# A change to a kernel

A Trainium2 kernel in raw Bass. Each change is traced through the code before it is run; then its result is given, and at the end why.

## The kernel

This version passes the check below. Parts that the changes do not touch are left out, as marked.

~~~python
from contextlib import ExitStack
import numpy as np
import concourse.bass as bass
from concourse import mybir
F32 = mybir.dt.float32
BF16 = mybir.dt.bfloat16
U32 = mybir.dt.uint32
I32 = mybir.dt.int32
U8 = mybir.dt.uint8
ALU = mybir.AluOpType
ACT = mybir.ActivationFunctionType
AX = mybir.AxisListType
B, S, D = 16, 128, 256
DC = D // 128
TOK = B * S
# ... lines 16 to 19 left out
        self.nc, self.dram = nc, dram
        self.turn_next = True
        def sb(name, shape, dt=F32):
            return ctx.enter_context(nc.sbuf_tensor(name, shape, dt))
        self.x = sb("x_tok", [128, B, D])
        self.xT = sb("x_chan", [128, DC, TOK])
        self.mem = sb("ctx_tok", [128, B, D])
        self.memT = sb("ctx_chan", [128, DC, TOK])
        self.ident = sb("ident", [128, 128])
        self.identb = sb("identb", [128, 128], BF16)
# ... lines 30 to 35 left out
        self.ps = ctx.enter_context(nc.psum_tensor("banks", [128, 8, 512], F32))
class Layer:
# ... lines 38 to 47 left out
    def sb(self, name, shape, dt=F32):
        return self.ctx.enter_context(self.nc.sbuf_tensor(f"{self.name}_{name}", shape, dt))
# ... lines 50 to 52 left out
    def sem_set(self, names):
        return {n: self.sem(n) for n in names.split()}
    def block(self):
        return self.ctx.enter_context(self.nc.Block())
def bc(ap, axis, n):
    ap = ap.unsqueeze(axis)
    return ap.broadcast_to([n if k == axis else m for k, m in enumerate(ap.shape)])
def pe_turn_x(pe, g, ready, turned, turned_out, first=0, stop=None):
    nc = g.nc
    for n in range(first, stop or TURNS) if g.turn_next else ():
        c, t0 = n % DC, n // DC * GROUP
        pe.wait_ge(ready, t0 + GROUP)
# ... lines 65 to 70 left out
def act_turn_x(act, g, turned, turned_out, first=0, stop=None):
# ... lines 72 to 78 left out
def dve_stats(v, g, t, added, ln_stats):
    v.wait_ge(*added)
    g.nc.vector.bn_stats(g.stats[:, t, :], g.x[:, t, :]).then_inc(ln_stats, 1)
def dve_norm(v, g, ln_stats, ln_mean, ln_sqrt, ln_out, have_stats=False):
    nc = g.nc
    for t in range(0 if have_stats else B):
        nc.vector.bn_stats(g.stats[:, t, :], g.x[:, t, :]).then_inc(ln_stats, 1)
    for t in range(B):
        v.wait_ge(ln_stats, t + 1)
# ... lines 88 to 90 left out
    v.wait_ge(ln_sqrt, 1)
    nc.vector.reciprocal(g.rstd[:], g.rstd[:]).then_inc(ln_mean, 1)
    v.wait_ge(ln_mean, B + 2)
    for t in range(B):
        nc.vector.tensor_scalar(g.x[:, t, :], g.x[:, t, :], g.moments[:, t, 0:1], g.rstd[:, t:t + 1],
                                ALU.subtract, ALU.mult).then_inc(ln_out, 1)
def act_norm(act, g, ln_mean, ln_sqrt):
    g.nc.scalar.activation(g.scratch[:], g.ones[:, 0:1], ACT.Sqrt)
    act.wait_ge(ln_mean, B + 1)
    g.nc.scalar.activation(g.rstd[:], g.rstd[:], ACT.Sqrt).then_inc(ln_sqrt, 1)
def load_shared(nc, g, wait_context):
    with Layer(nc, "load") as L:
        x_loaded, made, ready = L.sem("x_loaded"), L.sem("made"), L.sem("ready")
        turned, turned_out = L.sem("x_turned"), L.sem("x_turned_out")
        block = L.block()
        @block.sync
        def _(sp):
            sp.dma_start(g.x[:], g.dram["x"].rearrange("b s d -> s b d")).then_inc(x_loaded, 16)
            sp.dma_start(g.ident[:], g.dram["ident"]).then_inc(x_loaded, 16)
            sp.dma_start(g.mem[:], g.dram["ctx"].rearrange("b s d -> s b d")).then_inc(g.ctx_loaded, 16)
            sp.dma_start(g.memT[:], g.dram["ctxT"].rearrange("(c p) t -> p c t", p=128)).then_inc(g.ctx_loaded, 16)
# ... lines 112 to 117 left out
        def _(v):
            v.wait_ge(x_loaded, 32)
            nc.vector.tensor_copy(g.identb[:], g.ident[:]).then_inc(ready, B)
        @block.tensor
        def _(pe):
            pe_turn_x(pe, g, ready, turned, turned_out)
# ... lines 124 to 127 left out
    with Layer(nc, "store") as L:
        stored = L.sem("stored")
        block = L.block()
        @block.sync
        def _(sp):
            sp.dma_start(out.rearrange("b s d -> s b d"), g.x[:]).then_inc(stored, 16)
            sp.wait_ge(stored, 16)
HEADS, HD = 16, 16
PAIR = 2
def per_tile(L, name, shape, dt=F32):
    return [L.sb(f"{name}{t}", shape, dt) for t in range(PAIR)]
def by_head(banks):
    return banks.rearrange("p a (b n) -> p (a b) n", b=4)
def layer0_attention(nc, g):
    narrow_attention(nc, g, "l0a", rotary=True)
def layer3_attention(nc, g):
# ... lines 144 to 239 stand in the diff
        def _(v):
            V = nc.vector
# ... lines 242 to 306 stand in the diff
            dve_norm(v, g, s["ln_stats"], s["ln_mean"], s["ln_sqrt"], s["ln_out"], have_stats=True)
# ... lines 308 to 327 stand in the diff
                mm.then_inc(s["o_turned"], 1)
            def output(i):
                pe.wait_ge(s["o_out"], i + 1)
# ... lines 331 to 377 stand in the diff
def layer0_cross(nc, g):
    with Layer(nc, "l0x") as L:
        valid8 = L.sb("valid8", [128, B, 128], U8)
        valid = L.sb("valid", [128, B, 128])
        off = L.sb("off", [128, B, 128])
        sc = L.sb("sc", [128, B, 128])
        probs = L.sb("probs", [128, B, 128])
        probsT = L.sb("probsT", [128, B, 128])
        rowmax = L.sb("rowmax", [128, B])
        anyv = L.sb("anyv", [128, B])
        rsum = L.sb("rsum", [128, B])
        s = L.sem_set("loaded scores chain exped probs_turned probs_out read added "
                      "ln_stats ln_mean ln_sqrt ln_out x_turned x_turned_out")
        ps = g.ps
        block = L.block()
        @block.sync
        def _(sp):
            m = g.dram["mask"].rearrange("(a b) k -> a (b k)", a=1)
            sp.dma_start(valid8[:].rearrange("p b k -> p (b k)"), m.broadcast_to([128, B * 128])).then_inc(s["loaded"], 16)
        @block.tensor
        def _(pe):
            for i in range(B):
                for c in range(DC):
                    mm = nc.tensor.matmul(ps[:, 2 + i // 4, i % 4 * 128:(i % 4 + 1) * 128],
                                          g.xT[:, c, i * 128:(i + 1) * 128], g.memT[:, c, i * 128:(i + 1) * 128],
                                          start=c == 0, stop=c == 1)
            mm.then_inc(s["scores"], 1)
            pe.wait_ge(s["exped"], 1)
            for i in range(B):
                mm = nc.tensor.transpose(ps[:, 2 + i // 4, i % 4 * 128:(i % 4 + 1) * 128], probs[:, i, :], g.ident[:])
                if i % 4 == 3:
                    mm.then_inc(s["probs_turned"], 1)
            for i in range(B):
                n = i // 2
                if i % 4 == 0:
                    pe.wait_ge(s["probs_out"], i // 4 + 1)
                if i % 2 == 0 and n >= 4:
                    pe.wait_ge(s["added"], 2 * (n - 4) + 2)
                bank = (6, 7, 0, 1)[n % 4]
# ... lines 417 to 420 left out
        def _(v):
# ... lines 422 to 427 left out
            v.wait_ge(s["scores"], 1)
            nc.vector.tensor_tensor(sc[:], ps[:, 2:6, :].rearrange("p a (b n) -> p (a b) n", b=4), valid[:], ALU.mult).then_inc(s["chain"], 1)
            v.wait_ge(s["chain"], 4)
            nc.vector.tensor_tensor(sc[:], sc[:], off[:], ALU.add).then_inc(s["chain"], 1)
            v.wait_ge(s["chain"], 5)
            nc.vector.tensor_reduce(rowmax[:], sc[:], AX.X, ALU.max).then_inc(s["chain"], 1)
            v.wait_ge(s["chain"], 6)
            nc.vector.tensor_tensor(sc[:], sc[:], bc(rowmax[:], 2, 128), ALU.subtract).then_inc(s["chain"], 1)
            v.wait_ge(s["exped"], 1)
            nc.vector.tensor_reduce(rsum[:], probs[:], AX.X, ALU.add).then_inc(s["chain"], 1)
            v.wait_ge(s["chain"], 8)
            nc.vector.reciprocal(rsum[:], rsum[:]).then_inc(s["chain"], 1)
            v.wait_ge(s["chain"], 9)
            nc.vector.tensor_tensor(rsum[:], rsum[:], anyv[:], ALU.mult).then_inc(s["chain"], 1)
            v.wait_ge(s["chain"], 10)
            for i in range(B):
                v.wait_ge(s["read"], i // 2 * 2 + 2)
                bank = (6, 7, 0, 1)[i // 2 % 4]
# ... lines 446 to 450 left out
        def _(act):
            act.wait_ge(s["chain"], 7)
            nc.scalar.activation(probs[:], sc[:], ACT.Exp, scale=D ** -0.5).then_inc(s["exped"], 1)
            for n in range(4):
                act.wait_ge(s["probs_turned"], n + 1)
                nc.scalar.activation(probsT[:, 4 * n:4 * n + 4, :], ps[:, 2 + n, :].rearrange("p (b n) -> p b n", b=4),
                                     ACT.Copy).then_inc(s["probs_out"], 1)
# ... lines 458 to 461 left out
def layer0_ffn(nc, g):
    with Layer(nc, "l0f") as L:
# ... lines 464 to 475 left out
        s = L.sem_set("loaded logits chain exped score_turned score_out gated weights wt_out expert expert_out "
                      "added ln_stats ln_mean ln_sqrt ln_out x_turned x_turned_out")
        ps = g.ps
        block = L.block()
        @block.sync
        def _(sp):
            sp.dma_start(rw[:], g.dram["L0_ffn_router_w"].rearrange("(c p) n -> p c n", p=128)).then_inc(s["loaded"], 16)
            sp.dma_start(rb[:], g.dram["L0_ffn_router_b"].broadcast_to([128, ROUTED])).then_inc(s["loaded"], 16)
            sp.dma_start(ew[:], g.dram["L0_ffn_expert_w"].rearrange("(c p) n -> p c n", p=128)).then_inc(s["loaded"], 16)
            sp.dma_start(eb[:], g.dram["L0_ffn_expert_b"]).then_inc(s["loaded"], 16)
        @block.tensor
        def _(pe):
# ... lines 488 to 497 left out
            for n in range(B // 2):
                bank = n % 2
# ... lines 500 to 559 left out
KH, VH = 8, 16
# ... lines 561 to 563 left out
ROUNDS = 2 * KH
# ... lines 565 to 567 left out
def layer1_delta(nc, g):
    with Layer(nc, "l1a") as L:
# ... lines 570 to 583 left out
        rows = g.mem[:, 0:8, :].rearrange("p a n -> p (a n)")
# ... lines 585 to 609 left out
        ps = g.ps
        INV = 19
# ... lines 612 to 623 left out
        def heads(t, half):
            return t[:, half * HALF:(half + 1) * HALF, :]
# ... lines 626 to 743 left out
        def _(pe):
            MM = nc.tensor.matmul
            def project(i, u):
                for q in range(2):
                    t0 = (batch0(i) + 4 * q) * S
                    for c in range(DC):
                        mm = MM(ps[:, 2 * (u % 2) + q, :], wp[:, c, u * 128:(u + 1) * 128], g.xT[:, c, t0:t0 + 512], start=c == 0, stop=c == 1)
                mm.then_inc(s["proj"], 1)
# ... lines 752 to 771 left out
            def turn_output(h):
                for k in range(HALF):
                    mm = nc.tensor.transpose(slots(h)[:, k, :], go[:, HALF * h + k, :], g.ident[:])
                mm.then_inc(s["o_turned"], 1)
# ... lines 776 to 951 left out
        def _(act):
            A = nc.scalar.activation
# ... lines 954 to 1080 left out
        def _(v):
# ... lines 1082 to 1148 left out
            def invert(i):
                at = [INV * i]
# ... lines 1151 to 1159 left out
                n1, y1 = squares_of(blk, 1), squares_of(y, 1)
# ... lines 1161 to 1211 left out
                V.tensor_tensor(heads(go, h), heads(go, h), bc(rs[:, HALF * h:HALF * h + HALF], 2, 128), ALU.mult).then_inc(s["normed"], 1)
            def add(i, h):
                v.wait_ge(s["out"], 2 * i + h + 1)
                t = g.x[:, batch0(i) + 4 * h:batch0(i) + 4 * h + 4, :]
                V.tensor_tensor(t, unit(h).rearrange("p (b n) -> p b n", n=D), t, ALU.add).then_inc(s["added"], 1)
                if i >= ROUNDS - 2:
                    for b in range(4):
                        dve_stats(v, g, batch0(i) + 4 * h + b, (s["added"], 2 * i + h + 1), s["ln_stats"])
# ... lines 1220 to 1281 left out
                V.tensor_scalar(g.rstd[:, now], g.moments[:, now, 1], 1e-5, None, ALU.add).then_inc(s["ln_mean"], 1)
# ... lines 1283 to 1308 left out
        ps = g.ps
# ... lines 1310 to 1394 left out
                V.tensor_tensor(x4, x4, ps[:, 2 + n % QUADS, :].rearrange("p (t e) -> p t e", t=GROUP), ALU.add).then_inc(s["added"], 1)
            v.wait_ge(s["added"], DC * QUADS)
            dve_norm(v, g, s["ln_stats"], s["ln_mean"], s["ln_sqrt"], s["ln_out"])
EXPERTS, TOP, INNER, SHARED = 16, 4, 176, 352
CAP = 128
SLOTS = EXPERTS * CAP
def layer1_moe(nc, g):
    with Layer(nc, "l1f") as L:
# ... lines 1403 to 1409 left out
        earlier = L.sb("earlier", [128, 128])
# ... lines 1411 to 1418 left out
        before = L.sb("before", [128, B, EXPERTS])
        tmp = L.sb("tmp", [128, B, EXPERTS])
        rank = L.sb("rank", [128, TOP, B])
        kept = L.sb("kept", [128, TOP, B])
# ... lines 1423 to 1431 left out
        back = wgu[:].rearrange("p e c h n -> p (e c h n)")[:, 0:2 * TOP * D].rearrange(
            "p (t k n) -> p t k n", t=2, k=TOP)
# ... lines 1434 to 1439 left out
        ps = g.ps
# ... lines 1441 to 1591 left out
        def _(v):
# ... lines 1593 to 1665 left out
            for t in range(B):
                v.wait_ge(s[("gathered_even", "gathered_odd")[t % 2]], 16 * TOP * (t // 2 + 1))
                for k in range(TOP):
                    ins = V.scalar_tensor_tensor(g.x[:, t, :], back[:, t % 2, k, :], kept[:, k, t:t + 1], g.x[:, t, :], ALU.mult, ALU.add)
# ... lines 1670 to 1675 left out
KV = 4
def layer2_attention(nc, g):
    with Layer(nc, "l2a") as L:
# ... lines 1679 to 1682 left out
        maskf = L.sb("maskf", [128, 128])
        maskb = L.sb("maskb", [128, 4, 128], BF16)
        xi = L.sb("xi", [128, DC, 128])
        qT = L.sb("qT", [128, HEADS, 128])
        kT = L.sb("kT", [128, KV, 128])
        vals = L.sb("vals", [128, KV, 128])
        ready = L.sb("ready", [128, KV, 128])
        oT = L.sb("oT", [128, HEADS, 128])
        rsum = L.sb("rsum", [128, HEADS])
        shifted = L.sb("shifted", [128, HEADS, 128])
        probs = L.sb("probs", [128, HEADS, 128])
        probsT = L.sb("probsT", [128, HEADS, 128])
# ... lines 1695 to 1698 left out
        ps = g.ps
        HALF_HEADS = HEADS // 2
        SHARE = HEADS // KV
        block = L.block()
        def half_banks(h):
            return by_head(ps[:, 2 * h:2 * h + 2, :])
        def next_banks(h):
            return by_head(ps[:, 4 + 2 * h:6 + 2 * h, :])
        def heads(t, h):
            return t[:, h * HALF_HEADS:(h + 1) * HALF_HEADS, :]
        def tiles(engine, step):
            step(0, True, False)
            with engine.Fori(1, B - 1) as i:
                step(i, False, False)
            step(B - 1, False, True)
# ... lines 1714 to 1722 left out
        def _(act):
            A = nc.scalar.activation
            def stage(i):
                A(xi[:], g.xT[:, :, bass.ts(i, 128)], ACT.Copy).then_inc(s["staged"], 1)
# ... lines 1727 to 1736 left out
            def exps(i, h):
                act.wait_ge(s["shifted"], i * 2 + (h + 1))
                A(heads(probs, h), heads(shifted, h), ACT.Exp, scale=128 ** -0.5).then_inc(s["exped"], 1)
            def step(i, first, last):
                if not last:
                    stage(i + 1)
                exps(i, 0)
                exps(i, 1)
                if not last:
                    kv_out(i + 1)
                for h in range(2):
                    act.wait_ge(s["probs_turned"], i * 2 + (h + 1))
                    A(heads(probsT, h), half_banks(h), ACT.Copy).then_inc(s["probs_out"], 1)
                    if not last:
                        queries_out(i + 1, h)
                for h in range(2):
                    act.wait_ge(s["pv"], i * 2 + (h + 1))
                    A(heads(oT, h), half_banks(h), ACT.Copy).then_inc(s["o_out"], 1)
# ... lines 1755 to 1762 left out
        def _(v):
            V = nc.vector
            def shift(i, h):
                mx = rowmax[:, h * HALF_HEADS:(h + 1) * HALF_HEADS]
                v.wait_ge(s["scores"], i * 2 + (h + 1))
                V.tensor_reduce(mx, half_banks(h), AX.X, ALU.max).then_inc(s["maxed"], 1)
                v.wait_ge(s["maxed"], i * 2 + (h + 1))
                V.tensor_tensor(heads(shifted, h), half_banks(h), bc(mx, 2, 128), ALU.subtract).then_inc(s["shifted"], 1)
# ... lines 1771 to 1773 left out
                V.tensor_reduce(rs, heads(probs, h), AX.X, ALU.add).then_inc(s["summed"], 1)
# ... lines 1775 to 1779 left out
                V.tensor_tensor(heads(probs, h), heads(probs, h), bc(rs, 2, 128), ALU.mult).then_inc(s["normed"], 1)
            def add(i):
                v.wait_ge(s["out"], i + 1)
                V.tensor_tensor(g.x[:, i, :], ps[:, 6, 0:D], g.x[:, i, :], ALU.add).then_inc(s["added"], 1)
                dve_stats(v, g, i, (s["added"], i + 1), s["ln_stats"])
            def step(i, first, last):
                if not first:
                    v.wait_ge(s["pv"], i * 2)
                v.wait_ge(s["v_out"], i + 1)
                V.tensor_copy(vals[:], ready[:]).then_inc(s["vals_moved"], 1)
                for h in range(2):
                    shift(i, h)
                if not first:
                    add(i - 1)
                for h in range(2):
                    normalise(i, h)
            v.wait_ge(s["loaded"], 48)
            V.tensor_copy(maskb[:], bc(maskf[:], 1, 4)).then_inc(s["mask_made"], 1)
# ... lines 1798 to 1802 left out
        def _(pe):
            mm_, turn = nc.tensor.matmul, nc.tensor.transpose
# ... lines 1805 to 1818 left out
            def scores(i, h):
                pe.wait_ge(s["k_out"], i + 1)
                pe.wait_ge(s["q_out"], i * 2 + (h + 1))
                for q in (2 * h, 2 * h + 1):
                    mm_(ps[:, q, :], g.identb[:], maskb[:].rearrange("p h n -> p (h n)"), start=True, stop=False)
                    for k in range(4):
                        mm = mm_(ps[:, q, k * 128:(k + 1) * 128], qT[:, 4 * q + k, :], kT[:, (4 * q + k) // SHARE, :], start=False, stop=k == 3)
                mm.then_inc(s["scores"], 1)
            def output(i):
                pe.wait_ge(s["o_out"], i * 2 + 2)
                for h in range(HEADS):
                    mm = mm_(ps[:, 6, 0:D], oT[:, h, :], wo[:, h, :], start=h == 0, stop=h == HEADS - 1)
                mm.then_inc(s["out"], 1)
            def step(i, first, last):
# ... lines 1833 to 1872 left out
def layer2_cross(nc, g):
    with Layer(nc, "l2x") as L:
# ... lines 1875 to 1879 left out
        qT = L.sb("qT", [128, DC, TOK])
        sc = L.sb("sc", [128, B, 128])
        work = [L.sb(f"work{n}", [128, B, 128]) for n in range(2)]
        best = L.sb("best", [128, B, 8])
        probs = L.sb("probs", [128, B, 128])
        probsT = L.sb("probsT", [128, B, 128])
        rowmax = L.sb("rowmax", [128, B])
        rsum = L.sb("rsum", [128, B])
# ... lines 1888 to 1890 left out
        ps = g.ps
# ... lines 1892 to 1958 left out
        def _(v):
# ... lines 1960 to 1977 left out
            for r in range(rounds):
                for t in range(B):
                    ins = V.max(best[:, t, :], cur[:, t, :])
                link(ins)
                if r < rounds - 1:
                    for t in range(B):
                        ins = V.match_replace(work[r % 2][:, t, :], best[:, t, :], cur[:, t, :], -3.0e38)
# ... lines 1985 to 1990 left out
            V.tensor_tensor(probs[:], probs[:], keep[:], ALU.mult).then_inc(s["kept"], 1)
# ... lines 1992 to 2006 left out
def quantised_ffn(nc, g, name, inner, halves):
# ... lines 2008 to 2012 left out
    with Layer(nc, name) as L:
# ... lines 2014 to 2037 left out
        sh = per_tile(L, "sh", [128, 1])
        rh = per_tile(L, "rh", [128, 1])
        back = per_tile(L, "back", [128, D])
# ... lines 2041 to 2079 left out
                    P.tensor_tensor(g.x[:, bass.ds(j * PAIR + t, 1), :], g.x[:, bass.ds(j * PAIR + t, 1), :], back[t][:].unsqueeze(1), ALU.add).then_inc(s["added"], 1)
        @block.tensor
        def _(pe):
# ... lines 2083 to 2104 left out
            def step(j, last):
                if not last:
                    for t in range(PAIR):
                        pe.wait_ge(s["gu_done"], j * PAIR + (t + 1))
                        up(j + 1, t)
                for t in range(PAIR):
                    pe.wait_ge(s["back_made"], j * PAIR + (t + 1))
                    pe.wait_ge(s["hq_done"], j * PAIR + (t + 1))
                    for k, n in enumerate(W2):
                        mm = nc.tensor.transpose(bits[6 + t][0:n, k * 128:(k + 1) * 128], hq[t][:, k * 128:k * 128 + n], g.identb[:])
                    mm.then_inc(s["h_turned"], 1)
                for t in range(PAIR):
                    pe.wait_ge(s["h_turned_out"], j * PAIR + (t + 1))
                    for k, n in enumerate(W2):
                        mm = nc.tensor.matmul(down_bank[t], hqT[t][0:n, k, :], q2T[0:n, k, :], start=k == 0, stop=k == C2 - 1)
                    mm.then_inc(s["down"], 1)
# ... lines 2121 to 2125 left out
        def _(act):
            A = nc.scalar.activation
# ... lines 2128 to 2138 left out
            def step(j, last):
                for t in range(PAIR):
                    act.wait_ge(s["gu_done"], j * PAIR + (t + 1))
                    A(h[t][:], gu[t][:, 0:inner], curve).then_inc(s["act_done"], 1)
                for t in range(PAIR):
                    act.wait_ge(s["h_scaled"], j * PAIR + (t + 1))
                    A(hq[t][:], h[t][:], ACT.Identity, bias=unround[:, 0:1]).then_inc(s["hq_done"], 1)
                for t in range(PAIR):
                    act.wait_ge(s["h_turned"], j * PAIR + (t + 1))
                    ins = A(hqT[t][:, 0:whole, :], bits[6 + t][:, 0:whole * 128].rearrange("p (k n) -> p k n", n=128), ACT.Copy)
                    if whole < C2:
                        n = W2[-1]
                        ins = A(hqT[t][0:n, whole, :], bits[6 + t][0:n, whole * 128:C2 * 128], ACT.Copy)
                    ins.then_inc(s["h_turned_out"], 1)
# ... lines 2153 to 2156 left out
        def _(v):
# ... lines 2158 to 2197 left out
            def step(j, last):
                for t in range(PAIR):
                    v.wait_ge(s["act_done"], j * PAIR + (t + 1))
                    if not ternary:
                        V.tensor_tensor(h[t][:], h[t][:], gu[t][:, inner:], ALU.mult).then_inc(s["h_product"], 1)
                        v.wait_ge(s["h_product"], j * PAIR + (t + 1))
                    v.wait_ge(s["back_made"], j * PAIR + (t + 1))
                    V.tensor_reduce(sh[t][:], h[t][:], AX.X, ALU.max, apply_absolute_value=True).then_inc(s["h_max"], 1)
                    v.wait_ge(s["h_max"], j * PAIR + (t + 1))
                    V.tensor_scalar(sh[t][:], sh[t][:], 1.0 / 127.0, low, ALU.mult, ALU.max).then_inc(s["h_scale"], 1)
                    v.wait_ge(s["h_scale"], j * PAIR + (t + 1))
                    V.reciprocal(rh[t][:], sh[t][:]).then_inc(s["h_inverse"], 1)
                    v.wait_ge(s["h_inverse"], j * PAIR + (t + 1))
                    V.tensor_scalar(h[t][:], h[t][:], rh[t][:, 0:1], ROUND, ALU.mult, ALU.add).then_inc(s["h_scaled"], 1)
                if not last:
                    scale_up(j + 1)
                for t in range(PAIR):
                    v.wait_ge(s["added"], j * PAIR + (t + 1))
                    v.wait_ge(s["down"], j * PAIR + (t + 1))
                    V.scalar_tensor_tensor(back[t][:], down_bank[t], sh[t][:, 0:1], row2[:], ALU.mult, ALU.mult).then_inc(s["back_made"], 1)
# ... lines 2218 to 2221 left out
RH = 2
def layer3_retention(nc, g):
    with Layer(nc, "l3x") as L:
# ... lines 2225 to 2229 left out
        qT = L.sb("qT", [128, RH, TOK])
        kT = L.sb("kT", [128, RH, TOK])
        vals = L.sb("vals", [128, RH, B, 128])
# ... lines 2233 to 2239 left out
        ps = g.ps
# ... lines 2241 to 2252 left out
        def _(pe):
# ... lines 2254 to 2257 left out
                nc.tensor.matmul(ps[:, n % 2, :], wh[:, h, :], src[:, h, t * 512:(t + 1) * 512], start=True, stop=True).then_inc(s["proj"], 1)
# ... lines 2259 to 2287 left out
            for n in range(B // 2):
# ... lines 2289 to 2295 left out
                mm.then_inc(s["o_turned"], 1)
# ... lines 2297 to 2308 left out
        def _(act):
            for n, (dst, _, h, t) in enumerate(PROJ):
                act.wait_ge(s["proj"], n + 1)
# ... lines 2312 to 2320 left out
            for n in range(B // 2):
                act.wait_ge(s["o_turned"], n + 1)
# ... lines 2323 to 2326 left out
        def _(v):
            V = nc.vector
            count = [0]
            def link(ins):
                count[0] += 1
                ins.then_inc(s["chain"], 1)
                v.wait_ge(s["chain"], count[0])
            v.wait_ge(s["loaded"], 96)
            for n in range(RH * 4):
                h, t0 = n // 4, n % 4 * 4
                v.wait_ge(s["vals_made"], n + 1)
                V.tensor_copy(vals[:, h, t0:t0 + 4, :], ps[:, 2 + n % 2, :].rearrange("p (b n) -> p b n", b=4)).then_inc(s["vals_out"], 1)
            v.wait_ge(s["scores"], 1)
# ... lines 2340 to 2343 left out
            for t in range(B):
                v.wait_ge(s["read_out"], RH * 4 if t >= 12 else t // 4 + 5)
                ins = V.bn_stats(g.stats[:, t, :], o[:, t, :])
            link(ins)
            for t in range(B):
                ins = V.bn_aggr(g.moments[:, t, :], g.stats[:, t, :])
# ... lines 2350 to 2353 left out
            for t in range(B):
                ins = V.tensor_scalar(o[:, t, :], o[:, t, :], g.moments[:, t, 0:1], rstd[:, t:t + 1], ALU.subtract, ALU.mult)
# ... lines 2356 to 2364 left out
                V.tensor_tensor(g.x[:, i, :], ps[:, 2 + i // 2 % 2, i % 2 * D:(i % 2 + 1) * D], g.x[:, i, :], ALU.add).then_inc(s["added"], 1)
# ... lines 2366 to 2370 left out
def build_decoder(nc, dram, out, sublayers):
    with ExitStack() as ctx:
        g = Shared(nc, ctx, dram)
# ... lines 2374 to 2378 left out
def decay_masks():
    gam = (1.0 - 2.0 ** (-5.0 - np.arange(RH))).astype(np.float32)
    pos = np.arange(S, dtype=np.float32)
    expo = pos[None, :] - pos[:, None]
    d = np.where(expo[None] <= 0, gam[:, None, None] ** expo[None], 0.0)
    d = d / np.sqrt(d.sum(-1))[:, None, :] / np.sqrt(128.0)
    return d.transpose(2, 0, 1).astype(np.float32)
def shape_constants():
    inv = (1.0 / np.float32(10000.0) ** (np.arange(0, HD, 2, dtype=np.float32) / HD)).astype(np.float32)
    ang = np.arange(S, dtype=np.float32)[:, None] * inv[None, :]
    pos = np.arange(S)
    c = {
        "ident": np.eye(128, dtype=np.float32),
        "ropes": np.stack([np.sin(ang), np.cos(ang)], 1).astype(np.float32),
        "causal": np.where(pos[None, :] <= pos[:, None], 0.0, NEG).astype(np.float32),
    }
    c["iota16"] = np.broadcast_to(np.arange(EXPERTS, dtype=np.float32), (128, EXPERTS))
    c["earlier"] = (pos[:, None] < pos[None, :]).astype(np.float32)
    q, k = pos[:, None], pos[None, :]
    c["window"] = np.where((k <= q) & ((k < 4) | (k >= q - 31)), 0.0, NEG).astype(np.float32)
    c["retention_decay"] = decay_masks()
    c["diagonal_floor"] = np.where(q == k, 0.0, NEG).astype(np.float32)
# ... lines 2401 to 2407 stand in the diff
    t["l0a_w"] = np.concatenate([a[f"L0_attn_{n}"].T for n in ("Wq", "Wk", "Wv")], 1)
    t["l0a_wo"] = a["L0_attn_Wo"].T
    t["l3a_w"], t["l3a_wo"] = a["L3_attn_w_qkv"], a["L3_attn_w_out"]
    t["l3a_bias"] = np.concatenate([a["L3_attn_b_qkv"], a["L3_attn_b_out"]]).reshape(1, -1)
    t["mask"] = a["mask_BxS2_bk0"]
    for n in ("L0_ffn_router_b", "L0_ffn_expert_b"):
        t[n] = a[n].reshape(1, -1)
    for n in ("L0_ffn_router_w", "L0_ffn_expert_w"):
        t[n] = a[n]
    for n in ("L1_xattn_time_first", "L1_xattn_time_decay"):
        t[n] = a[n].reshape(DC, 128).T
    t["l2a_wq"], t["l2a_wk"], t["l2a_wv"], t["l2a_wo"] = (a[f"L2_attn_{n}"].T for n in ("wq", "wk", "wv", "wo"))
    t["l2x_wq"] = a["L2_xattn_W_qkv"][:D].T
    t["l2x_wo"] = a["L2_xattn_W_o"].T
    t["l2x_knobs"] = np.stack([a[f"L2_xattn_{n}"] for n in ("beta_q", "beta_k", "gate", "log_tau")]).reshape(1, 4)
    t["l2f_w1"], t["l2f_w2"] = a["L2_ffn_w_gate_up"], a["L2_ffn_w_down"]
# ... lines 2424 to 2426 left out
    heads = a["L1_attn_w_qkvz"].reshape(KH, 6, 128, D)
    w = heads[:, [1, 0, 2, 3, 4, 5]].reshape(KH, 768, DC, 128).transpose(0, 3, 2, 1)
    t["l1a_wp"], t["l1a_wz"] = w[..., :512].reshape(KH, 128, -1), w[..., 512:].reshape(KH, 128, -1)
    ba = a["L1_attn_w_ba"].reshape(KH, 2, 2, D)
    t["l1a_wba"] = np.concatenate([ba[:, 0].reshape(VH, D), ba[:, 1].reshape(VH, D)]).T
    cw = a["L1_attn_conv_w"].reshape(QKV, 128, CONV)
    t["l1a_conv"] = np.concatenate([np.stack([cw[KH:2 * KH], cw[:KH]], 1).reshape(-1, 128, CONV), cw[2 * KH:]]).reshape(-1, CONV)
# ... lines 2434 to 2440 left out
def kernel(**inputs):
# ... lines 2442 to 2446 left out
    arrays, dram = {}, {}
    for name, a in {**layouts(inputs), **shape_constants()}.items():
# ... lines 2449 to 2451 left out
        dram[name] = nc.dram_tensor(f"in_{name}_dram", a.shape, dt, kind="ExternalInput").ap()
# ... lines 2453 to 2456 left out
~~~

## The check

Each version is built for the chip and then run in the instruction-level simulator with its race detector on. The run must end, and the outputs must be finite and agree with the reference within bounds. A version can fail by a data race, a semaphore race, a deadlock, NaN or inf, wrong values, a read of memory that it has not written, or a refusal by the build. The simulator fills memory that was never written with NaN and refuses most reads of bytes that still belong to an earlier tile.

## Change 1, to the kernel above

~~~diff
--- before.py
+++ after.py
@@ -144,96 +144,114 @@
     narrow_attention(nc, g, "l3a", rotary=False)
 def narrow_attention(nc, g, name, rotary):
     HALF_HEADS = HEADS // 2
+    RING = 4
     with Layer(nc, name) as L:
         w = L.sb("w", [128, DC, 3 * D])
         wo = L.sb("wo", [128, DC, D])
         ropes = L.sb("ropes", [128, 2, HD // 2])
         maskb = L.sb("maskb", [128, 4, 128], BF16)
-        maskf = L.sb("maskf", [128, 2, 128])
+        maskf = L.sb("maskf", [128, 128])
+        fill = L.sb("fill", [128, 128])
         bias = L.sb("bias", [128, 4 * D])
-        xi = L.sb("xi", [128, DC, 128])
         qk = L.sb("qk", [128, 2 * HEADS, 2, HD // 2])
         t1 = L.sb("t1", [128, 2 * HEADS, 2, HD // 2])
         t2 = L.sb("t2", [128, 2 * HEADS, 2, HD // 2])
         rot = L.sb("rot", [128, 2 * HEADS, 32])
-        qT = L.sb("qT", [128, 4, 128])
-        kT = L.sb("kT", [128, 4, 4, 128])
-        ready = L.sb("ready", [128, HEADS, HD])
-        vals = L.sb("vals", [128, HEADS, HD + 1])
-        rsum = L.sb("rsum", [128, HEADS])
+        qT = L.sb("qT", [128, 2, 4, 128])
+        kT = L.sb("kT", [128, 2, 4, 128])
+        vals = L.sb("vals", [128, RING, HEADS, 32])
+        sums = L.sb("sums", [128, HEADS])
+        wideT = L.sb("wideT", [128, 4, 128])
         o = L.sb("o", [128, HEADS, HD])
         oT = L.sb("oT", [128, DC, 128])
         shifted = L.sb("shifted", [128, HEADS, 128])
         probs = L.sb("probs", [128, HEADS, 128])
         probsT = L.sb("probsT", [128, HEADS, 128])
         rowmax = L.sb("rowmax", [128, HEADS])
-        s = L.sem_set("loaded const mask_made biased staged proj qk_out rope_products roped packed "
-                      "packed_out vals_moved scores maxed shifted exped probs_turned probs_out pv summed normed "
-                      "o_turned o_out out kept added ln_stats ln_mean ln_sqrt ln_out x_turned x_turned_out")
+        s = L.sem_set("loaded zeroed ones_made mask_made biased qk_proj v_proj qk_out v_out rope_products roped packed qT_out kT_out "
+                      "scores filled maxed shifted exped probs_turned probs_out pv wide_out back inverted normed "
+                      "o_turned o_out out added ln_stats ln_mean ln_sqrt ln_out x_turned x_turned_out")
         ps = g.ps
-        psO = ps[:, 6, 0:HEADS * (HD + 1)].rearrange("p (h e) -> p h e", h=HEADS)
+        tokens_back = ps[:, 6, :].rearrange("p (h e) -> p h e", e=32)
         block = L.block()
         def half_banks(h):
             return by_head(ps[:, 2 * h:2 * h + 2, :])
         def heads(t, h):
             return t[:, h * HALF_HEADS:(h + 1) * HALF_HEADS, :]
-        def tiles(engine, step):
-            step(0, True, False)
-            with engine.Fori(1, B - 1) as i:
-                step(i, False, False)
-            step(B - 1, False, True)
         @block.sync
         def _(sp):
             sp.dma_start(w[:], g.dram[f"{name}_w"].rearrange("(c p) n -> p c n", p=128)).then_inc(s["loaded"], 16)
             sp.dma_start(wo[:], g.dram[f"{name}_wo"].rearrange("(c p) n -> p c n", p=128)).then_inc(s["loaded"], 16)
+            sp.dma_start(maskf[:], g.dram["causal"]).then_inc(s["loaded"], 16)
             if rotary:
                 sp.dma_start(ropes[:], g.dram["ropes"]).then_inc(s["loaded"], 16)
-                sp.dma_start(maskf[:, 0, :], g.dram["causal"]).then_inc(s["loaded"], 16)
                 sp.wait_ge(g.ctx_loaded, 32)
             else:
-                sp.dma_start(maskf[:], g.dram["causal_10000"]).then_inc(s["loaded"], 16)
                 sp.dma_start(bias[:], g.dram["l3a_bias"].broadcast_to([128, 4 * D])).then_inc(s["loaded"], 16)
+                sp.dma_start(fill[:], g.dram["causal_fill"]).then_inc(s["loaded"], 16)
+        loads = 16 * (4 if rotary else 5)
         @block.gpsimd
         def _(pool):
-            nc.gpsimd.memset(rot[:], 0.0).then_inc(s["const"], 1)
-            nc.gpsimd.memset(vals[:], 1.0).then_inc(s["const"], 1)
-            nc.gpsimd.memset(kT[:], 0.0).then_inc(s["const"], 1)
+            nc.gpsimd.memset(rot[:], 0.0).then_inc(s["zeroed"], 1)
+            nc.gpsimd.memset(vals[:], 1.0).then_inc(s["ones_made"], 1)
             if not rotary:
-                pool.wait_ge(s["loaded"], 64)
+                pool.wait_ge(s["loaded"], loads)
                 nc.gpsimd.tensor_tensor(g.x[:], g.x[:], bc(bias[:, 3 * D:], 1, B), ALU.add).then_inc(s["biased"], 1)
         @block.scalar
         def _(act):
             A = nc.scalar.activation
-            def stage(i):
-                A(xi[:], g.xT[:, :, bass.ts(i, 128)], ACT.Copy).then_inc(s["staged"], 1)
+            def queries_moved(i):
+                if not rotary:
+                    return
+                act.wait_ge(s["qk_proj"], i + 1)
+                if i:
+                    act.wait_ge(s["rope_products"], i)
+                A(qk[:].rearrange("p h a e -> p (h a e)"), ps[:, 4, :], ACT.Copy).then_inc(s["qk_out"], 1)
+            def values_moved(i):
+                if not rotary:
+                    return
+                act.wait_ge(s["v_proj"], i + 1)
+                A(vals[:, i % RING, :, 0:HD], ps[:, 5, 0:D].rearrange("p (h e) -> p h e", h=HEADS), ACT.Copy).then_inc(s["v_out"], 1)
             def packed(i):
                 act.wait_ge(s["packed"], i + 1)
-                A(qT[:], ps[:, 4, :].rearrange("p (q n) -> p q n", n=128), ACT.Copy)
-                for n in range(4):
-                    r = slice(32 * n, 32 * n + 32)
-                    ins = A(kT[r, :, n, :], ps[r, 5, :].rearrange("p (q n) -> p q n", n=128), ACT.Copy)
-                ins.then_inc(s["packed_out"], 1)
-            def end(i):
+                A(qT[:, i % 2], ps[:, 4, :].rearrange("p (q n) -> p q n", n=128), ACT.Copy).then_inc(s["qT_out"], 1)
+                A(kT[:, i % 2], ps[:, 5, :].rearrange("p (q n) -> p q n", n=128), ACT.Copy).then_inc(s["kT_out"], 1)
+            def exps(i, h):
+                act.wait_ge(s["shifted"], 2 * i + h + 1)
+                A(heads(probs, h), heads(shifted, h), ACT.Exp, scale=HD ** -0.5).then_inc(s["exped"], 1)
+            def probs_moved(i, h):
+                act.wait_ge(s["probs_turned"], 2 * i + h + 1)
+                A(heads(probsT, h), half_banks(h), ACT.Copy).then_inc(s["probs_out"], 1)
+            def wide_moved(i):
+                act.wait_ge(s["pv"], i + 1)
+                A(wideT[:], ps[:, 6, :].rearrange("p (q n) -> p q n", n=128), ACT.Copy).then_inc(s["wide_out"], 1)
+            def output_moved(i):
                 act.wait_ge(s["o_turned"], i + 1)
                 A(oT[:], ps[:, 7, 0:D].rearrange("p (c n) -> p c n", c=DC), ACT.Copy).then_inc(s["o_out"], 1)
-            def step(i, first, last):
-                if not last:
-                    stage(i + 1)
-                if not first:
-                    end(i - 1)
-                for h in range(2):
-                    act.wait_ge(s["shifted"], i * 2 + (h + 1))
-                    A(heads(probs, h), heads(shifted, h), ACT.Exp, scale=HD ** -0.5 if rotary else 1.0).then_inc(s["exped"], 1)
-                for h in range(2):
-                    act.wait_ge(s["probs_turned"], i * 2 + (h + 1))
-                    A(heads(probsT, h), half_banks(h), ACT.Copy).then_inc(s["probs_out"], 1)
-                    if h == 0 and not last:
-                        packed(i + 1)
-            act.wait_ge(s["const"], 3)
-            stage(0)
-            packed(0)
-            tiles(act, step)
-            end(B - 1)
+            act.wait_ge(s["ones_made"], 1)
+            for i in range(3):
+                queries_moved(i)
+                values_moved(i)
+                if i < 2:
+                    packed(i)
+            for i in range(B):
+                if i:
+                    wide_moved(i - 1)
+                if i + 2 < B:
+                    packed(i + 2)
+                if i > 1:
+                    output_moved(i - 2)
+                exps(i, 0)
+                if i + 3 < B:
+                    queries_moved(i + 3)
+                exps(i, 1)
+                probs_moved(i, 0)
+                if i + 3 < B:
+                    values_moved(i + 3)
+                probs_moved(i, 1)
+            output_moved(B - 2)
+            wide_moved(B - 1)
+            output_moved(B - 1)
             act_norm(act, g, s["ln_mean"], s["ln_sqrt"])
             act_turn_x(act, g, s["x_turned"], s["x_turned_out"])
         @block.vector
@@ -242,65 +260,65 @@
             cs = bc(bc(ropes[:, 0, :], 1, 2), 1, 2 * HEADS)
             sn = bc(ropes[:, 1, :], 1, 2 * HEADS)
             def front(i):
-                v.wait_ge(s["proj"], i + 1)
-                pv = ps[:, 5, 0:D].rearrange("p (h e) -> p h e", h=HEADS)
+                if i:
+                    v.wait_ge(s["packed"], i)
                 if not rotary:
-                    V.tensor_tensor(ready[:], pv, bias[:, 2 * D:3 * D].rearrange("p (h e) -> p h e", h=HEADS), ALU.add)
+                    v.wait_ge(s["qk_proj"], i + 1)
                     V.tensor_tensor(rot[:, :, 0:HD], ps[:, 4, :].rearrange("p (h e) -> p h e", e=HD),
                                     bias[:, 0:2 * D].rearrange("p (h e) -> p h e", e=HD), ALU.add).then_inc(s["roped"], 1)
+                    v.wait_ge(s["v_proj"], i + 1)
+                    V.tensor_tensor(vals[:, i % RING, :, 0:HD], ps[:, 5, 0:D].rearrange("p (h e) -> p h e", h=HEADS),
+                                    bias[:, 2 * D:3 * D].rearrange("p (h e) -> p h e", h=HEADS), ALU.add).then_inc(s["v_out"], 1)
                     return
-                V.tensor_copy(qk[:], ps[:, 4, :].rearrange("p (h a e) -> p h a e", a=2, e=HD // 2)).then_inc(s["qk_out"], 1)
-                V.tensor_copy(ready[:], pv)
                 v.wait_ge(s["qk_out"], i + 1)
+                if i:
+                    v.wait_ge(s["roped"], 2 * i)
                 V.tensor_tensor(t1[:], qk[:], cs, ALU.mult)
                 V.tensor_tensor(t2[:, :, 0, :], qk[:, :, 1, :], sn, ALU.mult)
                 V.tensor_tensor(t2[:, :, 1, :], qk[:, :, 0, :], sn, ALU.mult).then_inc(s["rope_products"], 1)
                 v.wait_ge(s["rope_products"], i + 1)
-                V.tensor_tensor(rot[:, :, 0:HD // 2], t1[:, :, 0, :], t2[:, :, 0, :], ALU.subtract)
+                V.tensor_tensor(rot[:, :, 0:HD // 2], t1[:, :, 0, :], t2[:, :, 0, :], ALU.subtract).then_inc(s["roped"], 1)
                 V.tensor_tensor(rot[:, :, HD // 2:HD], t1[:, :, 1, :], t2[:, :, 1, :], ALU.add).then_inc(s["roped"], 1)
             def normalise(i):
-                v.wait_ge(s["pv"], i + 1)
-                V.reciprocal(rsum[:], psO[:, :, HD]).then_inc(s["summed"], 1)
-                v.wait_ge(s["summed"], i + 1)
-                V.tensor_tensor(o[:], psO[:, :, 0:HD], bc(rsum[:], 2, HD), ALU.mult).then_inc(s["normed"], 1)
+                v.wait_ge(s["back"], i + 1)
+                V.reciprocal(sums[:], tokens_back[:, :, HD]).then_inc(s["inverted"], 1)
+                v.wait_ge(s["inverted"], i + 1)
+                V.tensor_tensor(o[:].rearrange("p (q n) e -> p n q e", n=4), tokens_back[:, :, 0:HD].rearrange("p (n q) e -> p n q e", n=4),
+                                bc(sums[:].rearrange("p (n q) -> p n q", n=4), 3, HD), ALU.mult).then_inc(s["normed"], 1)
             def add(i):
                 v.wait_ge(s["out"], i + 1)
+                if not rotary and i == 0:
+                    v.wait_ge(s["biased"], 1)
                 V.tensor_tensor(g.x[:, i, :], ps[:, 7, D:2 * D], g.x[:, i, :], ALU.add).then_inc(s["added"], 1)
                 dve_stats(v, g, i, (s["added"], i + 1), s["ln_stats"])
-            def move_values(i):
-                v.wait_ge(s["roped"], i + 1)
-                V.tensor_copy(vals[:, :, 0:HD], ready[:]).then_inc(s["vals_moved"], 1)
             def shift(i, h):
                 sc, sh = half_banks(h), heads(shifted, h)
                 mx = rowmax[:, h * HALF_HEADS:(h + 1) * HALF_HEADS]
-                at = i * 2 + (h + 1)
-                v.wait_ge(s["scores"], at)
+                at = 2 * i + h + 1
+                v.wait_ge(s["scores"], i + 1)
                 if not rotary:
-                    V.tensor_tensor(sh, sc, bc(maskf[:, 1, :], 1, HALF_HEADS), ALU.mult).then_inc(s["kept"], 1)
-                    v.wait_ge(s["kept"], i * 4 + (2 * h + 1))
-                    V.tensor_tensor(sh, sh, bc(maskf[:, 0, :], 1, HALF_HEADS), ALU.add).then_inc(s["kept"], 1)
-                    v.wait_ge(s["kept"], i * 4 + (2 * h + 2))
+                    V.tensor_tensor(sh, sc, bc(fill[:], 1, HALF_HEADS), ALU.max).then_inc(s["filled"], 1)
+                    v.wait_ge(s["filled"], at)
                     sc = sh
                 V.tensor_reduce(mx, sc, AX.X, ALU.max).then_inc(s["maxed"], 1)
                 v.wait_ge(s["maxed"], at)
                 V.tensor_tensor(sh, sc, bc(mx, 2, 128), ALU.subtract).then_inc(s["shifted"], 1)
-            def step(i, first, last):
-                shift(i, 0)
-                if not first:
+            v.wait_ge(s["loaded"], loads)
+            V.tensor_copy(maskb[:], bc(maskf[:], 1, 4)).then_inc(s["mask_made"], 1)
+            v.wait_ge(s["zeroed"], 1)
+            v.wait_ge(s["ones_made"], 1)
+            for i in range(3):
+                front(i)
+            for i in range(B):
+                for h in range(2):
+                    shift(i, h)
+                if i:
                     normalise(i - 1)
-                move_values(i)
-                shift(i, 1)
-                if not last:
-                    front(i + 1)
-                if not first:
-                    add(i - 1)
-            v.wait_ge(s["loaded"], 64)
-            V.tensor_copy(maskb[:], bc(maskf[:, 0, :], 1, 4)).then_inc(s["mask_made"], 1)
-            v.wait_ge(s["const"], 3)
-            front(0)
-            if not rotary:
-                v.wait_ge(s["biased"], 1)
-            tiles(v, step)
+                if i + 3 < B:
+                    front(i + 3)
+                if i > 1:
+                    add(i - 2)
+            add(B - 2)
             normalise(B - 1)
             add(B - 1)
             v.wait_ge(s["added"], B)
@@ -308,20 +326,61 @@
         @block.tensor
         def _(pe):
             mm_, turn = nc.tensor.matmul, nc.tensor.transpose
-            def project(i):
-                pe.wait_ge(s["staged"], i + 1)
-                for bank, n0, n1 in ((4, 0, 2 * D), (5, 2 * D, 3 * D)):
-                    for c in range(DC):
-                        mm = mm_(ps[:, bank, 0:n1 - n0], xi[:, c, :], w[:, c, n0:n1], start=c == 0, stop=c == 1)
-                mm.then_inc(s["proj"], 1)
+            def project(bank, i, n0, n1):
+                for c in range(DC):
+                    mm = mm_(ps[:, bank, 0:n1 - n0], g.xT[:, c, i * S:(i + 1) * S], w[:, c, n0:n1], start=c == 0, stop=c == 1)
+                return mm
+            def project_qk(i):
+                if i:
+                    pe.wait_ge(s["qT_out"], i)
+                project(4, i, 0, 2 * D).then_inc(s["qk_proj"], 1)
+            def project_v(i):
+                if i:
+                    pe.wait_ge(s["kT_out"], i)
+                project(5, i, 2 * D, 3 * D).then_inc(s["v_proj"], 1)
             def pack(i):
-                pe.wait_ge(s["roped"], i + 1)
+                pe.wait_ge(s["roped"], (i + 1) * (2 if rotary else 1))
+                pe.wait_ge(s["v_out"], i + 1)
                 for n in range(8):
                     mm = turn(ps[:, 4 + n // 4, n % 4 * 128:(n % 4 + 1) * 128],
                               rot[:, 4 * n:4 * n + 4, :].rearrange("p h e -> p (h e)"), g.ident[:])
                 mm.then_inc(s["packed"], 1)
+            def scores(i):
+                pe.wait_ge(s["qT_out"], i + 1)
+                pe.wait_ge(s["kT_out"], i + 1)
+                if i:
+                    pe.wait_ge(s["probs_out"], 2 * i)
+                for n in range(4):
+                    mm_(ps[:, n, :], g.identb[:], maskb[:].rearrange("p h n -> p (h n)"), start=True, stop=False)
+                for q in range(4):
+                    for n in range(4):
+                        rows = slice(32 * n, 32 * n + 32)
+                        mm = mm_(ps[:, n, q * 128:(q + 1) * 128], qT[rows, i % 2, q, :], kT[rows, i % 2, q, :], start=False, stop=q == 3)
+                mm.then_inc(s["scores"], 1)
+            def turn_probs(i, h):
+                pe.wait_ge(s["exped"], 2 * i + h + 1)
+                for k in range(HALF_HEADS):
+                    mm = turn(half_banks(h)[:, k, :], heads(probs, h)[:, k, :], g.ident[:])
+                mm.then_inc(s["probs_turned"], 1)
+            def values(i, h):
+                pe.wait_ge(s["probs_out"], 2 * i + h + 1)
+                if i:
+                    pe.wait_ge(s["normed"], i)
+                for n in (2 * h, 2 * h + 1):
+                    for q in range(4):
+                        mm = mm_(ps[32 * q:32 * q + 32, 6, n * 128:(n + 1) * 128], vals[:, i % RING, 4 * q + n, :], probsT[:, 4 * n + q, :],
+                                 start=True, stop=True)
+                if h == 1:
+                    mm.then_inc(s["pv"], 1)
+            def turn_back(i):
+                pe.wait_ge(s["wide_out"], i + 1)
+                for q in range(4):
+                    mm = turn(ps[:, 6, q * 128:(q + 1) * 128], wideT[:, q, :], g.ident[:])
+                mm.then_inc(s["back"], 1)
             def turn_output(i):
                 pe.wait_ge(s["normed"], i + 1)
+                if i:
+                    pe.wait_ge(s["added"], i)
                 of = o[:].rearrange("p h e -> p (h e)")
                 for c in range(DC):
                     mm = turn(ps[:, 7, c * 128:(c + 1) * 128], of[:, c * 128:(c + 1) * 128], g.ident[:])
@@ -331,47 +390,38 @@
                 for c in range(DC):
                     mm = mm_(ps[:, 7, D:2 * D], oT[:, c, :], wo[:, c, :], start=c == 0, stop=c == 1)
                 mm.then_inc(s["out"], 1)
-            def scores(i, h):
-                pe.wait_ge(s["packed_out"], i + 1)
-                for q in (2 * h, 2 * h + 1):
-                    if rotary:
-                        mm_(ps[:, q, :], g.identb[:], maskb[:].rearrange("p h n -> p (h n)"), start=True, stop=False)
-                    mm = mm_(ps[:, q, :], qT[:, q, :], kT[:, q, :, :].rearrange("p h n -> p (h n)"), start=not rotary, stop=True)
-                mm.then_inc(s["scores"], 1)
-            def turn_probs(i, h):
-                pe.wait_ge(s["exped"], i * 2 + (h + 1))
-                for k in range(HALF_HEADS):
-                    mm = turn(half_banks(h)[:, k, :], heads(probs, h)[:, k, :], g.ident[:])
-                mm.then_inc(s["probs_turned"], 1)
-            def values(i, h):
-                pe.wait_ge(s["vals_moved"], i + 1)
-                pe.wait_ge(s["probs_out"], i * 2 + (h + 1))
-                for k in range(h * HALF_HEADS, (h + 1) * HALF_HEADS):
-                    mm = mm_(psO[:, k, :], probsT[:, k, :], vals[:, k, :], start=True, stop=True)
-                if h == 1:
-                    mm.then_inc(s["pv"], 1)
-            def step(i, first, last):
-                if not first:
-                    turn_output(i - 1)
-                if not last:
-                    project(i + 1)
-                if not first:
-                    output(i - 1)
+            pe.wait_ge(s["loaded"], loads)
+            for i in range(3):
+                project_qk(i)
+                project_v(i)
+                if i < 2:
+                    pack(i)
+            pe.wait_ge(s["mask_made"], 1)
+            scores(0)
+            for i in range(B):
+                if i:
+                    values(i - 1, 1)
+                if i + 2 < B:
+                    pack(i + 2)
+                if i > 1:
+                    turn_output(i - 2)
+                if i:
+                    turn_back(i - 1)
+                if i + 3 < B:
+                    project_qk(i + 3)
                 turn_probs(i, 0)
-                if not last:
-                    pack(i + 1)
+                if i + 3 < B:
+                    project_v(i + 3)
                 turn_probs(i, 1)
-                for h in range(2):
-                    values(i, h)
-                    if not last:
-                        scores(i + 1, h)
-            pe.wait_ge(s["loaded"], 64)
-            pe.wait_ge(s["mask_made"], 1)
-            project(0)
-            pack(0)
-            for h in range(2):
-                scores(0, h)
-            tiles(pe, step)
+                if i > 1:
+                    output(i - 2)
+                values(i, 0)
+                if i + 1 < B:
+                    scores(i + 1)
+            values(B - 1, 1)
+            turn_output(B - 2)
+            output(B - 2)
+            turn_back(B - 1)
             turn_output(B - 1)
             output(B - 1)
             pe_turn_x(pe, g, s["ln_out"], s["x_turned"], s["x_turned_out"])
@@ -2401,7 +2451,7 @@
     c["outer_blocks"] = (q // BLK < k // BLK).astype(np.float32)
     c["fold_ident"] = np.tile(np.eye(64, dtype=np.float32), (2, 1))
     ahead = pos[None, :] > pos[:, None]
-    c["causal_10000"] = np.stack([np.where(ahead, -10000.0, 0.0), np.where(ahead, 0.0, HD ** -0.5)], 1).astype(np.float32)
+    c["causal_fill"] = np.where(ahead, -10000.0 * HD ** 0.5, -3.0e38).astype(np.float32)
     return c
 def layouts(a):
     t = {"x": a["x"], "ctx": a["ctx_2048"], "ctxT": a["ctx_2048"].reshape(TOK, D).T}
~~~

### Trace

1. Diff in order.
 - Buffers: `RING = 4`; `maskf` shrinks, `fill` is added, `xi`, `ready` and `rsum` go; `qT`/`kT` become two-slot, `vals` a four-slot ring 32 wide; `sums`, `wideT` are new.
 - Semaphores are renamed; `psO` becomes `tokens_back` on bank 6.
 - sync: `maskf` is always loaded; `fill` only without rotary; `loads` is 64 or 80.
 - gpsimd: `zeroed`, `ones_made`, `biased`.
 - scalar: copies of banks 4, 5, 6, 7 and the exps, unrolled.
 - vector: `front`, `normalise`, `add`, `shift` reordered three tiles ahead.
 - tensor: `project_qk` (bank 4), `project_v` (bank 5), `pack`, row-tiled `scores` (banks 0-3), column-tiled `values` (bank 6), `turn_back`.
 - constants: `causal_fill` replaces `causal_10000`.

2. Loads. Rotary issues w, wo, maskf, ropes: 64. The other issues w, wo, maskf, bias, fill: 80. Every waiter asks for the full total, so no partial count is met.

3. Banks 4 and 5 on the PE. `project_qk(0)`, `project_v(0)`, `pack(0)`, where `pack` waits `roped` and `v_out`. Rotary: does `pack(0)` overwrite bank 4 before ACT has read it? `roped` 2 follows `qk_out` 1; bank 5 is covered by `v_out` 1. `project_qk(1)` waits `qT_out` 1, `project_v(1)` waits `kT_out` 1. Non-rotary: `roped` 1 and `v_out` 1 both come from VectorE reads of the two banks. These close.

4. `rot`: `front(i)` waits `packed >= i`, and `pack` is its only reader. `qk` is rewritten after `rope_products >= i`; the third product carries that increment, the first two precede it on the same engine in FIFO. Is `t1` ordered for its read? VectorE waits `rope_products` i+1, whose instruction issues after `t1`'s. The removed code had that same form, and completion on a strict FIFO engine follows issue; the new `roped` wait 2i covers rereads of t1 and t2. `pack` needs 2(i+1), so both halves are complete.

5. `vals` ring. The write of tile i+3 goes to slot (i+3)%4 = (i-1)%4, last read by `values(i-1, 1)`. On ACT, `values_moved(i+3)` waits `v_proj` i+4; PE's `project_v(i+3)` in trip i comes after `values(i-1,1)` in program order, and matmuls complete in order per the Trainium skill's TensorE page. Closed. Non-rotary: `front(i+3)` also waits `v_proj`. Initial ones: ACT waits `ones_made`, VectorE too. Does PE's read see pool's ones transitively? Through `v_out`, yes. Columns 17..31 hold 1, harmless.

6. `qT` slots. `packed(i+2)` on ACT writes slot i%2, read by `scores(i)`. ACT waits `packed` i+3, incremented by `pack(i+2)`, which in PE trip i follows `scores(i)` (issued at the end of trip i-1). Closed.

7. Scores banks 0-3. `scores(i+1)` waits `probs_out` 2(i+1): both halves of `probsT` were copied out. `turn_probs(i,h)` writes half h after `exped` 2i+h+1, which follows `shifted`, the last VectorE read of that half; without rotary the last bank read is the `max`. `turn_probs(i,0)` writes banks 0,1 while VectorE reads 2,3: other banks. `shift(i,h)` waits `scores` i+1. Closed.
 Are the row tiles a hazard? For n in 0..3, rows 32n write bank n. Row tile n always writes its own bank, so distinct row tiles do not share a bank at once. The identity matmul on all four rows precedes in bank n; it is a full-row matmul using row groups that overlap the later tile. Accumulation: `start=True` covers the whole bank, then four adds on disjoint columns with `start=False`. Bits are set on all 512 columns, so the adds add. Head: rot rows of block n' in 0..7; blocks 0-3 are queries, block q holds heads 4q..4q+3, row group n is head 4q+n. So bank n, column q holds head 4q+n, stored at index 4n+q. `by_head` index k=4n+q. `values` uses `vals[..., 4q+n]` with `probsT[4n+q]`: matches. K rows are 32 with 16 zeros from `zeroed`. fp32 q/k added to bf16-mask groups: the passing code mixed them too, and `l2a` has `start=False` per 128-column piece.

8. `values(i,h)`: out partitions 32q..32q+31, bank 6, columns n*128. lhsT is [128 keys, 32], rhs [128 keys, 128 tokens]; out 32x128. Column tile by start partition is legal, and one bank with disjoint partitions is what the Trainium skill's PSUM page allows for column tiles. `start=True` clears the bank's bits in one quadrant only and nothing accumulates. Wait `normed >= i`: the bank's last VectorE read in `normalise(i-1)`. `turn_back(i)` waits `wide_out`. But trip i runs `values(i,0)` after `turn_back(i-1)`; `normed` i follows `back` i. In trip i PE at `values(i,0)` needs `normalise(i-1)`, which VectorE runs after `shift(i,*)`, needing `scores` i+1, already issued. Live.
 `values(i-1,1)` in the next trip sits after `scores(i)`; `probs_out` 2i already holds. `pv` i then lets ACT's `wide_moved(i-1)` run.

9. `probsT` rewrite. `probs_moved(i,0)` writes half 0 after `probs_turned` 2i+1; `turn_probs(i,0)` on PE follows `values(i-1,1)`. Closed. `probs` rewritten by `exps(i+1,0)`: waits `shifted` 2i+3, which follows `scores` i+2, which on PE follows both `turn_probs(i)`. Closed. `shifted` rewritten by `shift(i+1,h)` after `scores` i+2, which waited `probs_out` 2(i+1), after both exps. Closed.

10. Bank 6 layout. wideT[32q+e, n, token]; transposing block n gives tokens by columns n*128+32q+e, so slot h' = 4n+q. `tokens_back` (n q) is written to `o` "(q n)": o head 4q+n. Correct; sum at column 16. `bc(sums as p n q, axis 3, HD)` is [128,4,4,16], matching "p n q e". One PSUM input. `wideT` rewritten by `wide_moved(i)` after `pv` i+1, PE-ordered after `turn_back(i-1)`. Closed.

11. Bank 7. `turn_output(i)` waits `normed` i+1 and `added >= i`; ACT reads columns 0:256 of the earlier tile before `output`. `output(i)` waits `o_out`, so ACT is finished. VectorE's bank 7 read is closed by `added`. `o` rewritten by `normalise(i)` while `turn_output(i-1)` may read: `normalise(i)` waits `back` i+1, `turn_back(i)` is in trip i+1 after `turn_output(i-1)` on PE. Closed; at the tail `turn_output(B-2)` precedes `turn_back(B-1)`. `oT` rewritten after `o_turned` i+1, PE-ordered after `output(i-1)`: trip order gives `output(i-2)` before the next `turn_output(i-1)`. Closed.

12. Liveness, trip i=2. PE: `values(1,1)`, `pack(4)` needs `front(4)`: VectorE ran it in its trip 1, after `normalise(0)`, which needs `back` 1 from PE trip 1. `front(4)` needs `qk_out` 5, from ACT trip 1 between the exps, and `project_qk(4)` in PE trip 1 needs `qT_out` 4 from ACT's `packed(3)` in trip 1; `pack(3)` is PE trip 1. `v_out` 5 comes from ACT `values_moved(4)`, trip 1, after `probs_moved(1,0)`. `turn_output(0)` needs `normed` 1, VectorE trip 1. `turn_back(1)` needs `wide_out` 2, ACT trip 2 first. `output(0)` needs `o_out` 1, ACT `output_moved(0)` before exps. VectorE `add(0)` trip 2 comes after `front(5)`: needs `packed` 5 and, without rotary, `v_proj` 6, from PE trip 2 before `output(0)`. `turn_output(1)` in trip 3 needs `added` 1: fine. Prologue: `front(2)` needs `packed` 2 and `project_qk(2)`; `pack(2)` is in trip 0, ACT `packed(2)` in trip 0. Tail: `add(14)` needs `out` 15 from `output(14)`; VectorE trip 15 does `normalise(14)`, `add(13)`; then PE `turn_output(14)` needs `added` 14. Then `normalise(15)` needs `back` 16, `wide_moved(15)` comes after `output_moved(14)`. Live.

13. Values. Non-rotary mask: reference `where(masked, -10000, s/4)`. Now scores plus maskf NEG, then max with fill -40000, scaled by 0.25: -10000. Unmasked fill -3e38 leaves scores. If NEG were above -40000 but still many thousands below zero, both would underflow after exp. Row 0 has its diagonal unmasked. Bias in `g.x`: `biased` is awaited at `add(0)`; the projections read `xT`, not `x`.

14. Is `turn_probs` or `pe_turn_x` exposed at layer start? `project_qk(0)` waits only `loaded`; `xT` was finished before the previous block's end. SBUF: `qT` +2 KiB, `kT` -4 KiB, `vals` about +7 KiB, `wideT` +2 KiB, `xi` and `ready` -2 KiB; about +4.5 KiB net, with l1a and moe far larger layers. Growth is small.

15. Forecast: no fault found. The riskiest access is the four-slot `vals` overwrite, closed by `v_proj` behind `values(i-1, 1)` on the in-order PE; next the row-tiled adds, which keep one row tile per bank.

Verdict before the run: it passes the check (chance of passing: 77 in 100).

### Result

The version passed the check. It also gave the right result on a Trainium2 chip.

## Why change 1 passed

A near version failed with a data race:

~~~text
PsumBankConflict: PSUM bank conflict (core 0): PE WRITE(banks) and the earlier PE WRITE(banks) both use PSUM bank 0, partitions 0-31, and nothing orders them: the earlier instruction is PE instruction #59 and engine PE is only synchronized with PE instructions through #48. PSUM collision: two Tensor Engine matmuls from different row tiles (stationary operands at SBUF partitions 0 and 64, tiling mode 32x128) write the same PSUM bank quadrant (partitions 0-127 and 0-127) without ordering. The PE array runs different row tiles of one tiling mode concurrently; on trn2 this is NRT error 1004 (PSUM_COLLISION) at 4 or more fp32 columns per matmul and silently wrong sums at 1-2 columns.
[cut]
~~~

From that version to this one (the hunks that bear on the fault; 9 others are left out):

~~~diff
--- before.py
+++ after.py
@@ -274,5 +284,6 @@
                 V.reciprocal(sums[:], tokens_back[:, :, HD]).then_inc(s["inverted"], 1)
                 v.wait_ge(s["inverted"], i + 1)
-                V.tensor_tensor(o[:], tokens_back[:, :, 0:HD], bc(sums[:], 2, HD), ALU.mult).then_inc(s["normed"], 1)
+                V.tensor_tensor(o[:].rearrange("p (q n) e -> p n q e", n=4), tokens_back[:, :, 0:HD].rearrange("p (n q) e -> p n q e", n=4),
+                                bc(sums[:].rearrange("p (n q) -> p n q", n=4), 3, HD), ALU.mult).then_inc(s["normed"], 1)
             def add(i):
                 v.wait_ge(s["out"], i + 1)
@@ -285,5 +296,5 @@
                 mx = rowmax[:, h * HALF_HEADS:(h + 1) * HALF_HEADS]
                 at = 2 * i + h + 1
-                v.wait_ge(s["scores"], at)
+                v.wait_ge(s["scores"], i + 1)
                 if not rotary:
                     V.tensor_tensor(sh, sc, bc(fill[:], 1, HALF_HEADS), ALU.max).then_inc(s["filled"], 1)
@@ -330,15 +346,15 @@
                               rot[:, 4 * n:4 * n + 4, :].rearrange("p h e -> p (h e)"), g.ident[:])
                 mm.then_inc(s["packed"], 1)
-            def scores(i, h):
-                pe.wait_ge(s["packed_out"], 2 * i + 2)
-                if i:
-                    pe.wait_ge(s["probs_out"], 2 * i - 1 + h)
-                for q in (2 * h, 2 * h + 1):
-                    mm_(ps[:, q, :], g.identb[:], maskb[:].rearrange("p h n -> p (h n)"), start=True, stop=False)
-                for turn_ in range(2):
+            def scores(i):
+                pe.wait_ge(s["qT_out"], i + 1)
+                pe.wait_ge(s["kT_out"], i + 1)
+                if i:
+                    pe.wait_ge(s["probs_out"], 2 * i)
+                for n in range(4):
+                    mm_(ps[:, n, :], g.identb[:], maskb[:].rearrange("p h n -> p (h n)"), start=True, stop=False)
+                for q in range(4):
                     for n in range(4):
-                        q = 2 * h + (n + turn_) % 2
                         rows = slice(32 * n, 32 * n + 32)
-                        mm = mm_(ps[:, q, n * 128:(n + 1) * 128], qT[rows, i % 2, q, :], kT[rows, i % 2, q, :], start=False, stop=True)
+                        mm = mm_(ps[:, n, q * 128:(q + 1) * 128], qT[rows, i % 2, q, :], kT[rows, i % 2, q, :], start=False, stop=q == 3)
                 mm.then_inc(s["scores"], 1)
             def turn_probs(i, h):
@@ -351,7 +367,7 @@
                 if i:
                     pe.wait_ge(s["normed"], i)
-                for q in (2 * h, 2 * h + 1):
-                    for n in range(4):
-                        mm = mm_(ps[32 * n:32 * n + 32, 6, q * 128:(q + 1) * 128], vals[:, i % RING, 4 * q + n, :], probsT[:, 4 * q + n, :],
+                for n in (2 * h, 2 * h + 1):
+                    for q in range(4):
+                        mm = mm_(ps[32 * q:32 * q + 32, 6, n * 128:(n + 1) * 128], vals[:, i % RING, 4 * q + n, :], probsT[:, 4 * n + q, :],
                                  start=True, stop=True)
                 if h == 1:
~~~

The rule comes from the message, and the Trainium skill's PSUM page agrees: matmuls of different row tiles of one tiling mode may not write one PSUM bank quadrant unordered, and issue order on the PE does not count, since such row tiles run concurrently.

The fragile place is `scores`. Its row tile is `rows = slice(32 * n, 32 * n + 32)` and its output is `ps[:, n, q * 128:(q + 1) * 128]`. Row tile n therefore always writes bank n: tiles 0, 32, 64 and 96 own banks 0, 1, 2 and 3, and the four matmuls into one bank come from the same tile.

The near version used `q = 2 * h + (n + turn_) % 2` as the bank. For h = 0, `turn_` = 0, n = 0 and n = 2 both gave bank 0, with operands starting at partitions 0 and 64. Those are the bank and the partitions in the message.

The new bank order stores head 4q+n at index 4n+q. `values` matches it with `vals[:, i % RING, 4 * q + n, :]` against `probsT[:, 4 * n + q, :]`, and `normalise` restores the order with `"p (q n) e -> p n q e"`. The `shift` wait follows the single increment per tile: `s["scores"], i + 1`. The chip also gave the right result.

The trace in hindsight. The forecast was right. Step 7 decided it: "Row tile n always writes its own bank" is exactly what the near version broke. Step 15 ranked the `vals` ring first and this second.

One false number, step 14: "about +4.5 KiB net". Recounted, `qT` +2048, `kT` -4096, `vals` +7104, `wideT` +2048, `xi` and `ready` -2048 give 5056 bytes, about 4.9 KiB. Its "far larger layers" rested on shapes left out. Step 13's "reference" and NEG were not printed either.

The pass settles the doubts on liveness, ring reuse, space and the fill values for the simulator and build; the chip's right result backs the row and column tiling there.

To carry over. When a matmul group is split into row tiles by the operands' start partition, list the PSUM bank of each tile's output: no two different row tiles of one tiling mode may write one bank quadrant without ordering, whatever their columns.
